# A change to a kernel

A Trainium2 kernel in raw Bass. Each change is traced through the code before it is run; then its result is given, and at the end why.

## The inputs

The reference program's inputs, by name, type and shape:

~~~text
x: float32 [2, 128, 512]
ctx_1024: float32 [2, 2048, 512]
L0_xattn_Wq: float32 [512, 512]
L0_xattn_bq: float32 [512]
L0_xattn_Wk: float32 [512, 512]
L0_xattn_bk: float32 [512]
L0_xattn_Wv: float32 [512, 512]
L0_xattn_bv: float32 [512]
L0_xattn_Wo: float32 [512, 512]
L0_xattn_bo: float32 [512]
L0_attn_W_Q: float32 [512, 512]
L0_attn_W_K: float32 [512, 512]
L0_attn_W_V: float32 [512, 512]
L0_ffn_W_r: float32 [512, 512]
L0_ffn_W_k: float32 [512, 512]
L0_ffn_W_v: float32 [512, 512]
L0_ffn_mu_r: float32 [512]
L0_ffn_mu_k: float32 [512]
~~~

## The kernel

This version passes the check below. Parts that the changes do not touch are left out, as marked.

~~~python
from contextlib import ExitStack
import concourse.bass as bass
from concourse import mybir
F32 = mybir.dt.float32
F32R = mybir.dt.float32r
BF16 = mybir.dt.bfloat16
F16 = mybir.dt.float16
ALU = mybir.AluOpType
ACT = mybir.ActivationFunctionType
AX_X = mybir.AxisListType.X
P = 128
B = 2
LQ = 128
D = 512
KT = D // P
LK = 2048
H = 16
HD = D // H
MT = D // P
HPT = P // HD
CH = 512
NCH = LK // CH
TT = CH // P
NKT = LK // P
UNITS = MT + TT
UB = 2
NSLOT = 4
VC = 3 * HD + 1
SR = 3 * HD
HALF = NKT // 2
FH = HALF * LQ
DF = FH // 2
TG = P // H
NG = LQ // TG
EPS = 1e-5
SCALE = 1.0 / HD ** 0.5
LIFT = 14 * 0.6931471805599453 / SCALE
def perceiver(nc, x, ctx_t, wq, wk, wv, wo, w_q, w_k, w_v, f_r, f_k, f_v, cols, rows, ident, mask, out):
    v_dram = nc.dram_tensor("v_rows", [B, LQ, D], F32, kind="Internal").ap()
    wk_lo_dram = nc.dram_tensor("wk_lo_kept", [P, KT * D], F32, kind="Internal").ap()
    o_dram = nc.dram_tensor("mixed_rows", [B, LQ, D], F32, kind="Internal").ap()
    with ExitStack() as ctx:
        def sem(name):
            return ctx.enter_context(nc.semaphore(name))
        base = (nc.sbuf_base + 31) // 32 * 32
        at = [base]
        def place(name, shape, dt, size=None):
            n = 1
            for s in shape[1:]:
                n *= s
            n *= 2 if dt in (BF16, F16) else 4
            t = nc.alloc_sbuf_tensor_at(name, shape, dt, offset=at[0])
            at[0] += (n + 31) // 32 * 32
            return t
        k_hi = place("k_hi", [P, MT, LK], F32R)
        k_lo = place("k_lo", [P, MT, LK], F32R)
        v_at = at[0]
        v_parts = place("v_parts", [P, NKT, H, VC], BF16)
        w_at = at[0]
# ... lines 60 to 75 left out
        at[0] = both_at + 2 * KT * CH * 4
        p_full = place("p_full", [P, 2, FH], F32)
        at[0] = both_at + 4 * KT * CH * 4
# ... lines 79 to 81 left out
        at[0] = wk_lo_at
        stacks.append(place("k_stack3", [P, LK], F32R))
        at[0] = both_end
        q_stack = place("q_stack", [P, H, LQ], F32R)
        qa = place("qa", [P, B, D], F32)
        r1 = place("r1", [P, 2, D], F32)
        id32 = place("id32", [P, P], F32)
        id_r = place("id_r", [P, P], F32R)
        m_cols = place("m_cols", [P, 2, P], F32R)
        colt = place("colt", [P, 4, KT], F32)
        om = place("om", [P, 2, KT], F32)
        stat = place("stat", [P, 2, 6], F32)
        mv = place("mv", [P, 2, 2], F32)
        std = place("std", [P, 2], F32)
        rstd = place("rstd", [P, 2], F32)
        eps = place("eps", [P, 1], F32)
        pm = place("pm", [P, 4], F32)
        m_q = place("m_q", [P, 1], F32)
        rec = place("rec", [P, 4], F32)
        warm = place("warm", [P, 1], F32)
        assert at[0] <= nc.sbuf_top, (at[0], nc.sbuf_top)
        at[0] = v_at
        w_raw = place("w_raw", [P, 2, KT, D], F32)
        wq_sb = place("wq_sb", [P, KT, D], F32)
        x_in = place("x_in", [P, B, D], F32)
        xn0 = place("xn0", [P, B, D], F32)
        xn0_t = place("xn0_t", [P, KT, B, LQ], F32)
        assert at[0] <= w_at
        at[0] = base
        names = ["wo_sb", "w_v_sb", "w_k_sb", "w_q_sb", "f_k_sb", "f_r_sb", "f_v_sb"]
        wo_sb, w_v_sb, w_k_sb, w_q_sb, f_k_sb, f_r_sb, f_v_sb = [place(n, [P, KT, D], F32) for n in names]
        assert at[0] <= v_at
        at[0] = w_at
        x_res = place("x_res", [P, B, D], F32)
        bias_rows = place("bias_rows", [P, 2, D], F32)
        at[0] = wk_lo_at
        maskt = place("maskt", [P, 4, P], F32)
        vs = place("vs", [P, B, NG, HD], F32)
        at[0] = wk_lo_at + 8192
        xo = place("xo", [P, B, D], F32)
        a_t = place("a_t", [P, B, D], F32)
        x1 = place("x1", [P, B, D], F32)
        xn1 = place("xn1", [P, B, D], F32)
        assert at[0] <= both_at
        xn1_t = place("xn1_t", [P, B, KT, LQ], F32)
        og = place("og", [P, B, NG, HD], F32)
        o2 = place("o2", [P, B, D], F32)
        x2 = place("x2", [P, B, D], F32)
        xn2 = place("xn2", [P, B, D], F32)
        xp_t = place("xp_t", [P, KT, B, LQ + 1], F32)
        prev = place("prev", [P, 2, KT, B, LQ], F32)
        assert at[0] <= both_end
        at[0] = v_at
        g_m = place("g_m", [P, B, NG, P], F32)
        q_t = place("q_t", [HD, B, LQ, H], F32)
        k_t = place("k_t", [HD, B, LQ, H], F32)
        assert at[0] <= w_at
        at[0] = v_at
        xr = place("xr", [P, KT, B, LQ], F32)
        xk = place("xk", [P, KT, B, LQ], F32)
        relu = place("relu", [P, MT, B, LQ], F32)
        ka = place("ka", [P, MT, B, LQ], F32)
        assert at[0] <= w_at
        at[0] = both_end
        gate = place("gate", [P, B, D], F32)
        fin = place("fin", [P, B, D], F32)
        at[0] = base + 7 * 8192
        a_tt = place("a_tt", [P, B, KT, LQ], F32)
        v_sb = place("v_sb", [P, B, D], F32)
        assert at[0] <= v_at
        at[0] = both_end + 8192
        sq = place("sq", [P, B, D], F32)
        sk = place("sk", [P, B, D], F32)
        at[0] = both_end + 8192 + 8192 + 512
        mx = place("mx", [P, B, 48], F32)
        sm = place("sm", [P, B, 48], F32)
        rs = place("rs", [P, B, 48], F32)
        ps = ctx.enter_context(nc.psum_tensor("ps", [P, 8, 512], F32))
        in_x, in_wq, in_wv = sem("in_x"), sem("in_wq"), sem("in_wv")
        in_first = [sem(f"in_first{kt}") for kt in range(KT)]
        first_hi, first_lo = sem("first_hi"), sem("first_lo")
        in_small = sem("in_small")
        in_chunk = sem("in_chunk")
        q_stacked = sem("q_stacked")
        k_stacked = [sem(f"k_stacked{i}") for i in range(NSLOT)]
        wk_lo_kept = sem("wk_lo_kept")
        wk_lo_back = sem("wk_lo_back")
        eps_set = sem("eps_set")
        const_set = sem("const_set")
        ones_set = sem("ones_set")
        zeros_set = sem("zeros_set")
        exp_loaded = sem("exp_loaded")
        w_hi_set, w_lo_set = sem("w_hi_set"), sem("w_lo_set")
        ln_stat, ln_std, ln_out, ln_t, ln_tc = sem("ln_stat"), sem("ln_std"), sem("ln_out"), sem("ln_t"), sem("ln_tc")
        q_mm, q_out = sem("q_mm"), sem("q_out")
        q_hi_set, q_lo_set = sem("q_hi_set"), sem("q_lo_set")
        c_hi_set, c_lo_set = sem("c_hi_set"), sem("c_lo_set")
        unit_mm = sem("unit_mm")
        unit_hi = sem("unit_hi")
        unit_lo = sem("unit_lo")
        v_mid, v_low = sem("v_mid"), sem("v_low")
        s_mm, s_max = sem("s_mm"), sem("s_max")
        m_red, m_hi, m_lo, m_mm, m_row = sem("m_red"), sem("m_hi"), sem("m_lo"), sem("m_mm"), sem("m_row")
        st_mm, p_exp, pv_mm = sem("st_mm"), sem("p_exp"), sem("pv_mm")
        low_dve, low_pool = sem("low_dve"), sem("low_pool")
        acc_read, a_out, dve_chain = sem("acc_read"), sem("a_out"), sem("dve_chain")
        def k_slot(h):
            return stacks[h % NSLOT][:, :]
        def unit_no(b, c, u):
            return (b * NCH + c) * UNITS + u
        def v_units(n):
            return n // UNITS * TT + max(n % UNITS - MT, 0)
        T = {n: sem("t_" + n) for n in (
            "in_w0 in_w1 in_w2 in_w3 in_w4 in_w5 in_w6 in_x in_rows in_mask xo a a_tr a_tc y std ln xn tr tc qkv sub "
            "exp v_sb v_st v_ld soft kt_mm qt_mm q_tc k_tc g_mm g_m o_mm og o_st o_ld x2 ln2 std2 xn2 tr2 zero xp prev mix_k mix_r "
            "k_mm r_mm relu ka gate f_mm fin out om warm").split()}
        block = ctx.enter_context(nc.Block())
        NU = B * NCH * UNITS
        @block.sync
        def _(sp):
            def load_chunk(n):
                if n:
                    sp.wait_ge(c_hi_set, n)
                    sp.wait_ge(c_lo_set, n)
                if n == NCH:
                    sp.wait_ge(st_mm, 2 * (H - NSLOT + 1))
                sp.dma_start(c_raw[:, :, :], ctx_t[n]).then_inc(in_chunk, 16)
# ... lines 209 to 216 left out
            for b in range(B):
# ... lines 218 to 253 left out
                if b == B - 1:
                    sp.dma_start(x_res[:, :, :], x.rearrange("(b p) d -> p b d", p=P)).then_inc(T["in_x"], 16)
                    sp.dma_start(bias_rows[:, :, :], rows).then_inc(T["in_rows"], 16)
                    for i in range(NSLOT):
                        sp.wait_ge(k_stacked[i], 48 * B * H // NSLOT)
                    for i, (t, w) in enumerate(((wo_sb, wo), (w_v_sb, w_v), (w_k_sb, w_k), (w_q_sb, w_q),
                                                (f_k_sb, f_k), (f_r_sb, f_r), (f_v_sb, f_v))):
                        sp.dma_start(t[:, :, :], w).then_inc(T[f"in_w{i}"], 16)
                    sp.wait_ge(st_mm, 2 * B * H)
# ... lines 263 to 278 left out
        def _(pe):
            def x_transposed():
                pe.wait_ge(in_small, 32)
                for t in range(B):
                    pe.wait_ge(ln_out, t + 1)
                    for kt in range(KT):
                        last = pe.transpose(ps[:, 6 + t, kt * P:kt * P + P], xn0[:, t, kt * P:kt * P + P], id32[:, :])
                    last.then_inc(ln_t, 1)
            def project_q():
                pe.wait_ge(in_wq, 16)
                pe.wait_ge(ln_tc, B)
                for m in range(MT):
                    for kt in range(KT):
                        last = pe.matmul(ps[:, (0, 1, 6, 7)[m], 0:B * LQ], wq_sb[:, kt, m * P:m * P + P],
                                         xn0_t[:, kt, :, :].rearrange("p b q -> p (b q)"), start=kt == 0, stop=kt == KT - 1)
                    last.then_inc(q_mm, 1)
            def product(b, c, u, i, kt):
                n, s = unit_no(b, c, u), c % 2
                wh, xh = ((0, 0), (0, 1), (1, 0))[i]
                if u >= MT:
                    lhs = (c_lo if xh else c_hi)[:, s, kt, (u - MT) * P:(u - MT) * P + P]
                    rhs = (wv_lo if wh else wv_hi)[:, kt, :]
                else:
                    lhs = (wk_lo if wh else wk_hi)[:, kt, u * P:u * P + P]
                    rhs = (c_lo if xh else c_hi)[:, s, kt, :]
                return pe.matmul(ps[:, UB + n % 4, :], lhs, rhs, start=i == 0 and kt == 0, stop=i == 2 and kt == KT - 1)
            def project(b, c, u):
                n = unit_no(b, c, u)
                pe.wait_ge(unit_lo, n - 3)
                for i in range(3):
# ... lines 309 to 314 left out
                    for kt in range(KT):
                        last = product(b, c, u, i, kt)
                last.then_inc(unit_mm, 1)
            def project_first():
                for kt in range(KT):
# ... lines 320 to 329 left out
                for u in range(MT):
                    for i in (1, 2):
                        for kt in range(KT):
                            last = product(0, 0, u, i, kt)
                    last.then_inc(unit_mm, 1)
            def project_ahead(b, u):
                pe.wait_ge(c_hi_set, b * NCH + 1)
                pe.wait_ge(c_lo_set, b * NCH + 1)
                pe.wait_ge(p_exp, 4 * H * b - (2 if u == 0 else 0))
                for v in (u, u + 1):
                    for i in range(2):
                        for kt in range(KT):
                            product(b, 0, v, i, kt)
            def project_rest(b, u):
                pe.wait_ge(wk_lo_back, 16)
                for kt in range(KT):
                    last = product(b, 0, u, 2, kt)
                last.then_inc(unit_mm, 1)
            def scores(b, h, pair):
                g = b * H + h
# ... lines 350 to 361 left out
            def max_row(b, h):
                g = b * H + h
                pe.wait_ge(m_lo, g + 1)
                if g:
                    pe.wait_ge(m_row, g)
                pe.matmul(ps[:, 7, 0:P], m_cols[:, g % 2, :], id_r[:, :], start=True, stop=True).then_inc(m_mm, 1)
            def scores_t(b, h, i):
                g = b * H + h
                x_ = 2 * g + i
                if i == 0:
                    pe.wait_ge(m_row, g + 1)
                if x_ >= 2:
                    pe.wait_ge(p_exp, 2 * (x_ - 1))
                for k in range(HALF):
                    kt = i * HALF + k
                    last = pe.matmul(ps[:, 2 + 2 * (x_ % 2) + k // 4, (k % 4) * LQ:(k % 4) * LQ + LQ],
                                     k_slot(h)[:, kt * P:kt * P + P], q_stack[:, h, :], start=True, stop=True)
                last.then_inc(st_mm, 1)
            def weighted(b, h, i):
                g = b * H + h
# ... lines 382 to 388 left out
                for k in range(HALF):
                    kt = i * HALF + k
                    pe.matmul(ps[:, 6, col:col + VC], p_hi[:, x_ % 3, k * LQ:k * LQ + LQ],
                              v_parts[:, kt, h, :], start=kt == 0, stop=False)
                    last = pe.matmul(ps[:, 6, col + HD:col + VC], p_lo[:, x_ % 3, k * LQ:k * LQ + LQ],
                                     v_parts[:, kt, h, HD:VC], start=False, stop=kt == NKT - 1)
                last.then_inc(pv_mm, 1)
            for b in range(B):
                for c in range(NCH):
# ... lines 398 to 416 left out
                pe.wait_ge(unit_lo, (b + 1) * NCH * UNITS - 2)
                scores_t(b, 0, 0)
                scores(b, 1, 1)
                pe.wait_ge(unit_lo, (b + 1) * NCH * UNITS)
                scores_t(b, 0, 1)
                scores(b, 2, 0)
                max_row(b, 1)
                scores(b, 2, 1)
                pe.wait_ge(v_low, (b + 1) * NCH * TT)
                pe.wait_ge(const_set, 1)
                for h in range(1, H):
                    for i in range(2):
                        scores_t(b, h, i)
                        if h + 2 < H:
                            scores(b, h + 2, i)
                        if i == 0 and h + 1 < H:
                            max_row(b, h + 1)
                        weighted(b, h - 1, i)
                for i in range(2):
                    if b < B - 1:
                        project_ahead(b + 1, 2 * i)
                    weighted(b, H - 1, i)
            def gemm(o, lhs, rhs):
                for kt in range(KT):
                    last = pe.matmul(o, lhs(kt), rhs(kt), start=kt == 0, stop=kt == KT - 1)
                return last
            def transposes(t, src, done):
                for kt in range(KT):
                    last = pe.transpose(ps[:, t, kt * P:kt * P + P], src[:, t, kt * P:kt * P + P], id32[:, :])
                last.then_inc(done, 1)
            def mixing_transposes(t, src, bank, done):
                for m in range(MT):
                    last = pe.transpose(ps[:, bank, m * P:m * P + P], src[:, t, m * P:m * P + P], id32[:, :])
                last.then_inc(done, 1)
            def qkv(t, i):
                pe.wait_ge(T[f"in_w{1 + i}"], 16)
                w = (w_v_sb, w_k_sb, w_q_sb)[i]
                gemm(ps[:, (4 + 3 * t + i) % 8, :], lambda kt: xn1_t[:, t, kt, :], lambda kt: w[:, kt, :]).then_inc(T["qkv"], 1)
            def head_products(t):
                pe.wait_ge(T["q_tc"], 4 * t + 4)
                pe.wait_ge(T["k_tc"], 4 * t + 4)
                for i in range(NG // 4):
                    n = t * (NG // 4) + i
                    if n >= 2:
                        pe.wait_ge(T["g_m"], n - 1)
                    for j in range(4):
                        g = 4 * i + j
                        last = pe.matmul(ps[:, 5 + n % 2, j * P:j * P + P],
                                         k_t[:, t, g * TG:(g + 1) * TG, :].rearrange("p t h -> p (t h)"),
                                         q_t[:, t, g * TG:(g + 1) * TG, :].rearrange("p t h -> p (t h)"),
                                         start=True, stop=True)
                    last.then_inc(T["g_mm"], 1)
            def mixed(t):
                pe.wait_ge(T["v_ld"], 16 * (t + 1))
                pe.wait_ge(T["g_m"], (t + 1) * (NG // 4))
                for g in range(NG):
                    last = pe.matmul(ps[:, (4, 7)[t], g * HD:(g + 1) * HD], g_m[:, t, g, :], vs[:, t, g, :], start=True, stop=True)
                last.then_inc(T["o_mm"], 1)
            def second_transposed(t):
                pe.wait_ge(T["xn2"], t + 1)
                transposes(t, xn2, T["tr2"])
            def channel_mix(t):
                pe.wait_ge(T["mix_k"], KT * (t + 1))
                pe.wait_ge(T["in_w4"], 16)
                for m in range(MT):
                    last = gemm(ps[:, 2 + t, m * LQ:m * LQ + LQ], lambda kt: f_k_sb[:, kt, m * P:m * P + P], lambda kt: xk[:, kt, t, :])
                last.then_inc(T["k_mm"], 1)
                pe.wait_ge(T["in_w5"], 16)
                pe.wait_ge(T["mix_r"], KT * (t + 1))
                gemm(ps[:, (4, 7)[t], :], lambda kt: xr[:, kt, t, :], lambda kt: f_r_sb[:, kt, :]).then_inc(T["r_mm"], 1)
                if t == 0:
                    second_transposed(1)
                pe.wait_ge(T["in_w6"], 16)
                pe.wait_ge(T["ka"], t + 1)
                gemm(ps[:, 5 + t, :], lambda kt: ka[:, kt, t, :], lambda kt: f_v_sb[:, kt, :]).then_inc(T["f_mm"], 1)
            pe.wait_ge(s_max, 4 * B * H)
            for t in range(B):
                pe.wait_ge(T["a"], t + 1)
                transposes(t, a_t, T["a_tr"])
            pe.wait_ge(T["in_w0"], 16)
            for t in range(B):
                pe.wait_ge(T["a_tc"], t + 1)
                gemm(ps[:, 2 + t, :], lambda kt: a_tt[:, t, kt, :], lambda kt: wo_sb[:, kt, :]).then_inc(T["y"], 1)
            for t in range(B):
                pe.wait_ge(T["xn"], t + 1)
                transposes(t, xn1, T["tr"])
                pe.wait_ge(T["tc"], t + 1)
                for i in range(3 - t):
                    qkv(t, i)
            for t in range(B):
                pe.wait_ge(T["soft"], 2 * t + 1)
                mixing_transposes(t, sk, 3, T["kt_mm"])
                pe.wait_ge(T["soft"], 2 * t + 2)
                mixing_transposes(t, sq, 2, T["qt_mm"])
                if t == 0:
                    qkv(1, 2)
                    head_products(0)
            mixed(0)
            head_products(1)
            mixed(1)
            second_transposed(0)
            channel_mix(0)
            channel_mix(1)
        @block.scalar
        def _(act):
            def chunk_hi(n):
                act.wait_ge(in_chunk, 16 * n)
                if n % NCH >= 2:
                    act.wait_ge(unit_mm, (n - 1) * UNITS)
                elif n >= NCH:
                    act.wait_ge(low_dve, n // NCH * H)
                    act.wait_ge(low_pool, 2 * (n // NCH * H))
                act.activation(c_hi[:, n % 2, :, :], c_raw[:, :, :], ACT.Copy).then_inc(c_hi_set, 1)
            def x_std():
                act.wait_ge(eps_set, 1)
                for t in range(B):
                    act.wait_ge(ln_stat, t + 1)
                    act.activation(std[:, t:t + 1], mv[:, t, 1:2], ACT.Sqrt, bias=eps[:, :]).then_inc(ln_std, 1)
            def x_transposed():
                for t in range(B):
                    act.wait_ge(ln_t, t + 1)
                    act.activation(xn0_t[:, :, t, :], ps[:, 6 + t, :].rearrange("p (k q) -> p k q", k=KT), ACT.Copy).then_inc(ln_tc, 1)
            def project_q():
                for m in range(MT):
                    act.wait_ge(q_mm, m + 1)
                    act.activation(qa[:, :, m * P:m * P + P],
                                   ps[:, (0, 1, 6, 7)[m], 0:B * LQ].rearrange("p (b q) -> p b q", b=B),
                                   ACT.Identity, bias=colt[:, 0, m:m + 1]).then_inc(q_out, 1)
                act.wait_ge(q_out, MT)
            def q_high(b):
                if b:
                    act.wait_ge(pv_mm, 2 * H * b)
                act.activation(q_hi[:, :], qa[:, b, :], ACT.Copy).then_inc(q_hi_set, 1)
            def v_middle(n):
                v = v_units(n)
                act.wait_ge(unit_lo, n + 1)
                act.activation(v_parts[:, v % NKT, :, 2 * HD:3 * HD],
                               r1[:, v % 2, :].rearrange("p (h e) -> p h e", h=H), ACT.Copy).then_inc(v_mid, 1)
            def exps(g, i):
                x_ = 2 * g + i
                act.wait_ge(st_mm, x_ + 1)
                src = ps[:, 2 + 2 * (x_ % 2):4 + 2 * (x_ % 2), :].rearrange("p b c -> p (b c)")
                if g:
                    if i == 0:
                        act.wait_ge(low_dve, g)
                    act.wait_ge(low_pool, x_ - 1)
                act.activation(p_full[:, x_ % 2, :], src, ACT.Exp, scale=SCALE).then_inc(p_exp, 1)
                if x_ >= 3:
                    act.wait_ge(pv_mm, x_ - 2)
                act.activation(p_hi[:, x_ % 3, :], src, ACT.Exp, scale=SCALE).then_inc(p_exp, 1)
            def max_row(b, h):
                g = b * H + h
                act.wait_ge(m_mm, g + 1)
                act.activation(q_stack[SR:P, h, :], ps[SR:P, 7, 0:LQ], ACT.Copy).then_inc(m_row, 1)
            for kt in range(KT):
                act.wait_ge(in_first[kt], 32)
                act.activation(wk_hi[:, kt, :], w_raw[:, 0, kt, :], ACT.Copy).then_inc(first_hi if kt < KT - 1 else w_hi_set, 1)
                act.activation(c_hi[:, 0, kt, :], c_raw[:, kt, :], ACT.Copy).then_inc(first_hi if kt < KT - 1 else c_hi_set, 1)
            act.wait_ge(in_wv, 16)
            act.activation(wv_hi[:, :, :], w_raw[:, 1, :, :], ACT.Copy).then_inc(w_hi_set, 1)
            x_std()
            act.wait_ge(in_small, 32)
            for b in range(B):
                if b:
                    q_high(b)
                for c in range(NCH):
                    for u in range(UNITS):
# ... lines 584 to 591 left out
                        if u >= MT:
                            if n == MT:
                                act.wait_ge(w_lo_set, 2)
                            act.activation(v_parts[:, c * TT + u - MT, :, HD:2 * HD],
                                           ps[:, UB + n % 4, :].rearrange("p (h e) -> p h e", h=H), ACT.Copy).then_inc(unit_hi, 1)
                            if u > MT:
                                v_middle(n - 1)
# ... lines 599 to 608 left out
                        if u == 1 and c + 1 < NCH:
                            chunk_hi(b * NCH + c + 1)
                exps(b * H, 0)
                max_row(b, 1)
                exps(b * H, 1)
                for h in range(1, H):
                    exps(b * H + h, 0)
                    if h + 1 < H:
                        max_row(b, h + 1)
                    exps(b * H + h, 1)
            warmed = [B]
            def load_table(func):
                act.wait_ge(exp_loaded, warmed[0])
                act.activation(warm[:, :], eps[:, :], func).then_inc(exp_loaded, 1)
                warmed[0] += 1
            def layer_std(t, stat_done, done):
                act.wait_ge(stat_done, t + 1)
                act.activation(std[:, t:t + 1], mv[:, t, 1:2], ACT.Sqrt, bias=eps[:, :]).then_inc(done, 1)
            def key_query_exp(t, i):
                act.wait_ge(T["sub"], 2 * t + i + 1)
                s_ = (sk, sq)[i]
                act.activation(s_[:, t, :], s_[:, t, :], ACT.Exp).then_inc(T["exp"], 1)
            def v_out(t):
                act.wait_ge(T["qkv"], 3 * t + 1)
                act.activation(v_sb[:, t, :], ps[:, 4 + 3 * t, :], ACT.Copy).then_inc(T["v_sb"], 1)
            def query_rows(t):
                act.wait_ge(T["qt_mm"], t + 1)
                for j in range(HPT):
                    act.activation(q_t[:, t, :, :].rearrange("p q (m j) -> p j m q", j=HPT)[:, j, :, :],
                                   ps[HD * j:HD * j + HD, 2, :].rearrange("p (m q) -> p m q", m=MT), ACT.Copy).then_inc(T["q_tc"], 1)
            def mixed_out(t):
                act.wait_ge(T["o_mm"], t + 1)
                act.activation(og[:, t, :, :].rearrange("p g e -> p (g e)"), ps[:, (4, 7)[t], :], ACT.Copy).then_inc(T["og"], 1)
            def positive(t):
                act.wait_ge(T["k_mm"], t + 1)
                act.activation(relu[:, :, t, :], ps[:, 2 + t, :].rearrange("p (m q) -> p m q", m=MT), ACT.Relu).then_inc(T["relu"], 1)
            load_table(ACT.Sqrt)
            for t in range(B):
                act.wait_ge(T["a_tr"], t + 1)
                act.activation(a_tt[:, t, :, :].rearrange("p k q -> p (k q)"), ps[:, t, :], ACT.Copy).then_inc(T["a_tc"], 1)
            for t in range(B):
                layer_std(t, T["ln"], T["std"])
                if t == B - 1:
                    load_table(ACT.Exp)
                act.wait_ge(T["tr"], t + 1)
                act.activation(xn1_t[:, t, :, :].rearrange("p k q -> p (k q)"), ps[:, t, :], ACT.Copy).then_inc(T["tc"], 1)
            v_out(0)
            key_query_exp(0, 0)
            key_query_exp(0, 1)
            v_out(1)
            key_query_exp(1, 0)
            query_rows(0)
            key_query_exp(1, 1)
            load_table(ACT.Sqrt)
            query_rows(1)
            mixed_out(0)
            layer_std(0, T["ln2"], T["std2"])
            mixed_out(1)
            act.wait_ge(T["zero"], 1)
            act.wait_ge(T["om"], 1)
            for t in range(B):
                if t:
                    layer_std(t, T["ln2"], T["std2"])
                    load_table(ACT.Sigmoid)
                    positive(0)
                act.wait_ge(T["tr2"], t + 1)
                act.activation(xp_t[:, :, t, 1:LQ + 1], ps[:, t, :].rearrange("p (k q) -> p k q", k=KT), ACT.Copy).then_inc(T["xp"], 1)
                act.wait_ge(T["xp"], t + 1)
                for i in (1, 0):
                    for kt in range(KT):
                        act.activation(prev[:, i, kt, t, :], xp_t[:, kt, t, 0:LQ], ACT.Copy, scale=om[:, i, kt:kt + 1]).then_inc(T["prev"], 1)
            for t in range(B):
                if t:
                    positive(t)
                act.wait_ge(T["r_mm"], t + 1)
                act.activation(gate[:, t, :], ps[:, (4, 7)[t], :], ACT.Sigmoid).then_inc(T["gate"], 1)
        @block.vector
        def _(dve):
            chain = [0]
            def link(ins):
                chain[0] += 1
                ins.then_inc(dve_chain, 1)
                dve.wait_ge(dve_chain, chain[0])
            dve.memset(eps[:, :], EPS).then_inc(eps_set, 1)
            def chunk_lo(n):
                dve.wait_ge(c_hi_set, n + 1)
                if n // NCH and n % NCH == 0:
                    dve.wait_ge(st_mm, 2 * (n // NCH * H - NSLOT + 3))
                elif n // NCH and n % NCH == 1:
                    dve.wait_ge(pv_mm, 2 * H * (n // NCH))
                dve.tensor_tensor(c_lo[:, n % 2, :, :], c_raw[:, :, :], c_hi[:, n % 2, :, :].bitcast(F32),
                                  ALU.subtract).then_inc(c_lo_set, 1)
            def x_norm():
                dve.wait_ge(in_x, 16)
                for t in range(B):
                    link(dve.bn_stats(stat[:, t, :], x_in[:, t, :]))
                    dve.bn_aggr(mv[:, t, :], stat[:, t, :]).then_inc(ln_stat, 1)
                dve.wait_ge(ln_stat, B)
                for t in range(B):
                    dve.wait_ge(ln_std, t + 1)
                    link(dve.reciprocal(rstd[:, t:t + 1], std[:, t:t + 1]))
                    dve.tensor_scalar(xn0[:, t, :], x_in[:, t, :], mv[:, t, 0:1], rstd[:, t:t + 1],
                                      ALU.subtract, ALU.mult).then_inc(ln_out, 1)
                dve.wait_ge(in_small, 32)
                link(dve.tensor_copy(id_r[:, :], id32[:, :]))
            def next_chunk_hi(b):
                n = (b + 1) * NCH
                dve.wait_ge(in_chunk, 16 * n)
                dve.wait_ge(st_mm, 2 * ((b + 1) * H - NSLOT + 2))
                dve.tensor_copy(c_hi[:, 0, :, :], c_raw[:, :, :]).then_inc(c_hi_set, 1)
            def q_low(b):
                dve.wait_ge(q_hi_set, b + 1)
                dve.tensor_tensor(q_lo[:, :], qa[:, b, :], q_hi[:, :].bitcast(F32), ALU.subtract).then_inc(q_lo_set, 1)
            def maxima(b, h, pair):
                g = b * H + h
                if g and pair == 0:
                    dve.wait_ge(m_lo, g)
                for i in (2 * pair, 2 * pair + 1):
                    dve.wait_ge(s_mm, 4 * g + i + 1)
                    dve.tensor_reduce(pm[:, i:i + 1], ps[:, (4 * g + i) % 2, :], AX_X, ALU.max).then_inc(s_max, 1)
            def maximum(b, h):
                g = b * H + h
                dve.wait_ge(s_max, 4 * g + 4)
                dve.tensor_reduce(m_q[:, :], pm[:, :], AX_X, ALU.max).then_inc(m_red, 1)
                dve.wait_ge(m_red, g + 1)
                if g >= 2:
                    dve.wait_ge(m_mm, g - 1)
                dve.tensor_scalar(m_cols[:, g % 2, SR:SR + 1], m_q[:, :], -1.0, LIFT, ALU.mult, ALU.add).then_inc(m_hi, 1)
                dve.tensor_scalar(pm[:, 0:1], m_q[:, :], -1.0, LIFT, ALU.mult, ALU.add).then_inc(m_hi, 1)
                dve.wait_ge(m_hi, 2 * g + 2)
                dve.tensor_tensor(m_cols[:, g % 2, SR + 1:SR + 2], pm[:, 0:1],
                                  m_cols[:, g % 2, SR:SR + 1].bitcast(F32), ALU.subtract).then_inc(m_lo, 1)
            def lows(b, h):
                x_ = 2 * (b * H + h)
                dve.wait_ge(p_exp, 2 * (x_ + 1))
                if x_ >= 3:
                    dve.wait_ge(pv_mm, x_ - 2)
                dve.tensor_tensor(p_lo[:, x_ % 3, 0:DF], p_full[:, 0, 0:DF], p_hi[:, x_ % 3, 0:DF], ALU.subtract).then_inc(low_dve, 1)
            def gather(b, m):
                k = b * MT + m
                dve.wait_ge(pv_mm, 2 * HPT * (k + 1))
                acc = ps[:, 6, 0:HPT * VC].rearrange("p (j c) -> p j c", j=HPT)
                dst = qa[:, b, m * P:m * P + P].rearrange("p (j e) -> p j e", j=HPT)
                dve.tensor_reduce(dst, acc[:, :, 0:3 * HD].rearrange("p j (c e) -> p j e c", c=3), AX_X, ALU.add).then_inc(acc_read, 1)
                dve.reciprocal(rec[:, :], acc[:, :, VC - 1]).then_inc(acc_read, 1)
            def weigh(b, m):
                k = b * MT + m
                dve.wait_ge(acc_read, 2 * (k + 1))
                dst = qa[:, b, m * P:m * P + P].rearrange("p (j e) -> p j e", j=HPT)
                dve.tensor_tensor(dst, dst, rec[:, :].unsqueeze(2).to_broadcast([P, HPT, HD]), ALU.mult).then_inc(a_out, 1)
                dve.wait_ge(a_out, k + 1)
# ... lines 760 to 813 left out
                    if b < B - 1 and h == H - 2:
                        next_chunk_hi(b)
                    if b < B - 1 and h == H - 1:
                        chunk_lo((b + 1) * NCH)
            gather(B - 1, MT - 1)
            weigh(B - 1, MT - 1)
            dve.wait_ge(T["in_rows"], 16)
            for t in range(B):
                dve.tensor_tensor(a_t[:, t, :], qa[:, t, :], bias_rows[:, 0, :], ALU.add).then_inc(T["a"], 1)
            def layernorm(t, src, dst, stat_done, std_done, out_done):
                link(dve.bn_stats(stat[:, t, :], src[:, t, :]))
                dve.bn_aggr(mv[:, t, :], stat[:, t, :]).then_inc(stat_done, 1)
                dve.wait_ge(stat_done, t + 1)
                dve.wait_ge(std_done, t + 1)
                link(dve.reciprocal(rstd[:, t:t + 1], std[:, t:t + 1]))
                dve.tensor_scalar(dst[:, t, :], src[:, t, :], mv[:, t, 0:1], rstd[:, t:t + 1],
                                  ALU.subtract, ALU.mult).then_inc(out_done, 1)
            def groups(t, i):
                bank = (4 + 3 * t + 1 + i) % 8
                pattern = ("p (h e) -> p e h", "p (h e) -> p h e")[i]
                c = (slice(0, HD), slice(HD, HD + H))[i]
                return ps[:, bank, :].rearrange(pattern, h=H), (sk, sq)[i][:, t, :].rearrange(pattern, h=H), c
            def spread(a, n):
                return a.unsqueeze(2).to_broadcast([P, a.shape[1], n])
            def less_maximum(t, i):
                dve.wait_ge(T["qkv"], 3 * t + i + 2)
                src, dst, c = groups(t, i)
                link(dve.tensor_reduce(mx[:, t, c], src, AX_X, ALU.max))
                dve.tensor_tensor(dst, src, spread(mx[:, t, c], src.shape[2]), ALU.subtract).then_inc(T["sub"], 1)
            def by_sum(t, i):
                dve.wait_ge(T["exp"], 2 * t + i + 1)
                src, dst, c = groups(t, i)
                link(dve.tensor_reduce(sm[:, t, c], dst, AX_X, ALU.add))
                link(dve.reciprocal(rs[:, t, c], sm[:, t, c]))
                dve.tensor_tensor(dst, dst, spread(rs[:, t, c], dst.shape[2]), ALU.mult).then_inc(T["soft"], 1)
            def key_rows(t):
                dve.wait_ge(T["kt_mm"], t + 1)
                for j in range(HPT):
                    dve.tensor_copy(k_t[:, t, :, :].rearrange("p q (m j) -> p j m q", j=HPT)[:, j, :, :],
                                    ps[HD * j:HD * j + HD, 3, :].rearrange("p (m q) -> p m q", m=MT)).then_inc(T["k_tc"], 1)
            def masked(t, i):
                n = t * (NG // 4) + i
                dve.wait_ge(T["g_mm"], n + 1)
                dve.tensor_tensor(g_m[:, t, 4 * i:4 * i + 4, :].rearrange("p g c -> p (g c)"), ps[:, 5 + n % 2, :],
                                  maskt[:, :, :].rearrange("p g c -> p (g c)"), ALU.mult).then_inc(T["g_m"], 1)
            def second_residual(t):
                dve.wait_ge(T["o_ld"], 16 * (t + 1))
                dve.tensor_tensor(x2[:, t, :], x1[:, t, :], o2[:, t, :], ALU.add).then_inc(T["x2"], 1)
                dve.wait_ge(T["x2"], t + 1)
                layernorm(t, x2, xn2, T["ln2"], T["std2"], T["xn2"])
            def token_shift(t):
                dve.wait_ge(T["xp"], t + 1)
                dve.wait_ge(T["o_mm"], B)
                for n, (i, dst, done) in enumerate(((1, xk, T["mix_k"]), (0, xr, T["mix_r"]))):
                    for kt in range(KT):
                        dve.wait_ge(T["prev"], (2 * t + n) * KT + kt + 1)
                        dve.scalar_tensor_tensor(dst[:, kt, t, :], xp_t[:, kt, t, 1:LQ + 1], colt[:, 2 + i, kt:kt + 1],
                                                 prev[:, i, kt, t, :], ALU.mult, ALU.add).then_inc(done, 1)
            def squared_relu(t):
                dve.wait_ge(T["relu"], t + 1)
                dve.tensor_tensor(ka[:, :, t, :], relu[:, :, t, :], relu[:, :, t, :], ALU.mult).then_inc(T["ka"], 1)
            def final(t):
                dve.wait_ge(T["gate"], t + 1)
                dve.wait_ge(T["f_mm"], t + 1)
                link(dve.tensor_tensor(fin[:, t, :], ps[:, 5 + t, :], gate[:, t, :], ALU.mult))
                dve.tensor_tensor(fin[:, t, :], fin[:, t, :], x2[:, t, :], ALU.add).then_inc(T["fin"], 1)
            dve.wait_ge(T["xo"], 2)
            for t in range(B):
                dve.wait_ge(T["y"], t + 1)
                link(dve.tensor_tensor(x1[:, t, :], ps[:, 2 + t, :], xo[:, t, :], ALU.add))
                layernorm(t, x1, xn1, T["ln"], T["std"], T["xn"])
            dve.wait_ge(m_mm, B * H)
            for t, i in ((0, 0), (0, 1), (1, 0)):
                less_maximum(t, i)
                by_sum(t, i)
            key_rows(0)
            dve.wait_ge(T["in_mask"], 16)
            less_maximum(1, 1)
            masked(0, 0)
            masked(0, 1)
            by_sum(1, 1)
            masked(0, 2)
            masked(0, 3)
            key_rows(1)
            for i in range(NG // 4):
                masked(1, i)
            second_residual(0)
            token_shift(0)
            second_residual(1)
            squared_relu(0)
            token_shift(1)
            final(0)
            squared_relu(1)
            final(1)
        @block.gpsimd
        def _(pool):
            def v_lowest(n):
                v = v_units(n)
                pool.wait_ge(v_mid, v + 1)
                pool.tensor_tensor(v_parts[:, v % NKT, :, 0:HD], r1[:, v % 2, :].rearrange("p (h e) -> p h e", h=H),
                                   v_parts[:, v % NKT, :, 2 * HD:3 * HD], ALU.subtract).then_inc(v_low, 1)
            def ones(b, i):
                pool.memset(k_slot(i)[SR:P, :].bitcast(F32), 1.0).then_inc(ones_set, 1)
                pool.wait_ge(ones_set, NSLOT * b + i + 1)
            for b in range(B):
                for c in range(NCH):
                    if c == 1:
                        if b:
                            pool.wait_ge(st_mm, 2 * H * b)
                        else:
                            pool.wait_ge(T["om"], 1)
                        pool.wait_ge(v_low, v_units(unit_no(b, c, 0)))
                        pool.memset(q_stack[SR:P, :, :].bitcast(F32), 0.0).then_inc(zeros_set, 1)
                        pool.wait_ge(zeros_set, b + 1)
                    if c == NCH - 1:
                        pool.wait_ge(c_lo_set, (b + 1) * NCH)
                        pool.wait_ge(unit_mm, unit_no(b, c, 0))
                        pool.wait_ge(v_low, v_units(unit_no(b, c, 0)))
                        for i in range(NSLOT - 1):
                            ones(b, i)
                        pool.wait_ge(wk_lo_kept, 16)
                        pool.wait_ge(unit_mm, unit_no(b, c, MT))
                        ones(b, NSLOT - 1)
                    for u in range(MT, UNITS):
                        v_lowest(unit_no(b, c, u))
                    if b == 0 and c == 0:
                        pool.wait_ge(q_mm, MT)
                        pool.wait_ge(v_low, TT)
                        pool.memset(v_parts[:, :, :, VC - 1], 1.0).then_inc(const_set, 1)
                        pool.memset(m_cols[:, :, :].bitcast(F32), 0.0).then_inc(const_set, 1)
                        pool.wait_ge(in_small, 32)
                        pool.tensor_scalar(om[:, :, :], colt[:, 2:4, :], -1.0, 1.0, ALU.mult, ALU.add).then_inc(T["om"], 1)
                for h in range(H):
                    for i, first in ((0, DF), (1, 0)):
                        x_ = 2 * (b * H + h) + i
                        pool.wait_ge(p_exp, 2 * (x_ + 1))
                        if x_ >= 3:
                            pool.wait_ge(pv_mm, x_ - 2)
                        pool.tensor_tensor(p_lo[:, x_ % 3, first:FH], p_full[:, i, first:FH], p_hi[:, x_ % 3, first:FH],
                                           ALU.subtract).then_inc(low_pool, 1)
            pool.wait_ge(T["in_x"], 16)
            pool.wait_ge(T["in_rows"], 16)
            for t in range(B):
                pool.tensor_tensor(xo[:, t, :], x_res[:, t, :], bias_rows[:, 1, :], ALU.add).then_inc(T["xo"], 1)
            pool.wait_ge(pv_mm, 2 * B * H)
            pool.memset(xp_t[:, :, :, 0:1], 0.0).then_inc(T["zero"], 1)
def kernel(**inputs):
    import numpy as np
# ... lines 962 to 964 left out
    def tiles(w):
        return np.ascontiguousarray(w.reshape(KT, P, D).transpose(1, 0, 2))
    def col(v):
        return v.reshape(KT, P).T
# ... lines 969 to 984 left out
    for name, v in data.items():
        v = np.ascontiguousarray(v)
        arrays[f"in_{name}"] = v
        args.append(nc.dram_tensor(f"in_{name}", v.shape, F32, kind="ExternalInput").ap())
    out = nc.dram_tensor("out", [B * LQ, D], F32, kind="ExternalOutput").ap()
# ... lines 990 to 993 left out
~~~

## The check

Each version is built for the chip and then run in the instruction-level simulator with its race detector on. The run must end, and the outputs must be finite and agree with the reference within bounds. A version can fail by a data race, a semaphore race, a deadlock, NaN or inf, wrong values, a read of memory that it has not written, or a refusal by the build. The simulator fills memory that was never written with NaN and refuses most reads of bytes that still belong to an earlier tile.

## Change 1, to the kernel above

~~~diff
--- before.py
+++ after.py
@@ -136,7 +136,7 @@
         q_t = place("q_t", [HD, B, LQ, H], F32)
         k_t = place("k_t", [HD, B, LQ, H], F32)
         assert at[0] <= w_at
-        at[0] = v_at
+        at[0] = v_at + B * NG * P * 4
         xr = place("xr", [P, KT, B, LQ], F32)
         xk = place("xk", [P, KT, B, LQ], F32)
         relu = place("relu", [P, MT, B, LQ], F32)
@@ -466,26 +466,34 @@
                                          q_t[:, t, g * TG:(g + 1) * TG, :].rearrange("p t h -> p (t h)"),
                                          start=True, stop=True)
                     last.then_inc(T["g_mm"], 1)
-            def mixed(t):
+            def mixed(t, between):
                 pe.wait_ge(T["v_ld"], 16 * (t + 1))
                 pe.wait_ge(T["g_m"], (t + 1) * (NG // 4))
                 for g in range(NG):
                     last = pe.matmul(ps[:, (4, 7)[t], g * HD:(g + 1) * HD], g_m[:, t, g, :], vs[:, t, g, :], start=True, stop=True)
-                last.then_inc(T["o_mm"], 1)
+                    if g == NG - 1:
+                        last.then_inc(T["o_mm"], 1)
+                    between(g)
+            def last_queries(g):
+                if g % 4 == 3:
+                    kt = g // 4
+                    mm = pe.matmul(ps[:, 1, :], xn1_t[:, 1, kt, :], w_q_sb[:, kt, :], start=kt == 0, stop=kt == KT - 1)
+                    if kt == KT - 1:
+                        mm.then_inc(T["qkv"], 1)
+            def mix_keys(t, n):
+                m, kt = n // KT, n % KT
+                mm = pe.matmul(ps[:, 2 + t, m * LQ:m * LQ + LQ], f_k_sb[:, kt, m * P:m * P + P], xk[:, kt, t, :],
+                               start=kt == 0, stop=kt == KT - 1)
+                if n == MT * KT - 1:
+                    mm.then_inc(T["k_mm"], 1)
             def second_transposed(t):
                 pe.wait_ge(T["xn2"], t + 1)
                 transposes(t, xn2, T["tr2"])
-            def channel_mix(t):
-                pe.wait_ge(T["mix_k"], KT * (t + 1))
-                pe.wait_ge(T["in_w4"], 16)
-                for m in range(MT):
-                    last = gemm(ps[:, 2 + t, m * LQ:m * LQ + LQ], lambda kt: f_k_sb[:, kt, m * P:m * P + P], lambda kt: xk[:, kt, t, :])
-                last.then_inc(T["k_mm"], 1)
+            def channel_gate(t):
                 pe.wait_ge(T["in_w5"], 16)
                 pe.wait_ge(T["mix_r"], KT * (t + 1))
                 gemm(ps[:, (4, 7)[t], :], lambda kt: xr[:, kt, t, :], lambda kt: f_r_sb[:, kt, :]).then_inc(T["r_mm"], 1)
-                if t == 0:
-                    second_transposed(1)
+            def channel_values(t):
                 pe.wait_ge(T["in_w6"], 16)
                 pe.wait_ge(T["ka"], t + 1)
                 gemm(ps[:, 5 + t, :], lambda kt: ka[:, kt, t, :], lambda kt: f_v_sb[:, kt, :]).then_inc(T["f_mm"], 1)
@@ -501,22 +509,33 @@
                 pe.wait_ge(T["xn"], t + 1)
                 transposes(t, xn1, T["tr"])
                 pe.wait_ge(T["tc"], t + 1)
-                for i in range(3 - t):
+                for i in range((3, 1)[t]):
                     qkv(t, i)
-            for t in range(B):
-                pe.wait_ge(T["soft"], 2 * t + 1)
-                mixing_transposes(t, sk, 3, T["kt_mm"])
-                pe.wait_ge(T["soft"], 2 * t + 2)
-                mixing_transposes(t, sq, 2, T["qt_mm"])
-                if t == 0:
-                    qkv(1, 2)
-                    head_products(0)
-            mixed(0)
+            pe.wait_ge(T["soft"], 1)
+            mixing_transposes(0, sk, 3, T["kt_mm"])
+            pe.wait_ge(T["soft"], 2)
+            mixing_transposes(0, sq, 2, T["qt_mm"])
+            qkv(1, 1)
+            head_products(0)
+            pe.wait_ge(T["in_w3"], 16)
+            mixed(0, last_queries)
+            pe.wait_ge(T["soft"], 3)
+            mixing_transposes(1, sk, 3, T["kt_mm"])
+            pe.wait_ge(T["soft"], 4)
+            mixing_transposes(1, sq, 2, T["qt_mm"])
             head_products(1)
-            mixed(1)
             second_transposed(0)
-            channel_mix(0)
-            channel_mix(1)
+            pe.wait_ge(T["in_w4"], 16)
+            pe.wait_ge(T["mix_k"], KT)
+            mixed(1, lambda g: mix_keys(0, g))
+            channel_gate(0)
+            channel_values(0)
+            second_transposed(1)
+            pe.wait_ge(T["mix_k"], KT * B)
+            for n in range(MT * KT):
+                mix_keys(1, n)
+            channel_gate(1)
+            channel_values(1)
         @block.scalar
         def _(act):
             def chunk_hi(n):
@@ -658,14 +677,25 @@
             v_out(1)
             key_query_exp(1, 0)
             query_rows(0)
+            mixed_out(0)
             key_query_exp(1, 1)
             load_table(ACT.Sqrt)
             query_rows(1)
-            mixed_out(0)
-            layer_std(0, T["ln2"], T["std2"])
-            mixed_out(1)
             act.wait_ge(T["zero"], 1)
             act.wait_ge(T["om"], 1)
+            for t in range(B):
+                layer_std(t, T["ln2"], T["std2"])
+                if t:
+                    load_table(ACT.Sigmoid)
+                act.wait_ge(T["tr2"], t + 1)
+                act.activation(xp_t[:, :, t, 1:LQ + 1], ps[:, t, :].rearrange("p (k q) -> p k q", k=KT), ACT.Copy).then_inc(T["xp"], 1)
+                act.wait_ge(T["xp"], t + 1)
+                for i in (1, 0):
+                    for kt in range(KT):
+                        act.activation(prev[:, i, kt, t, :], xp_t[:, kt, t, 0:LQ], ACT.Copy, scale=om[:, i, kt:kt + 1]).then_inc(T["prev"], 1)
+                if t == 0:
+                    mixed_out(1)
+                    positive(0)
             for t in range(B):
                 if t:
                     layer_std(t, T["ln2"], T["std2"])
@@ -863,7 +893,7 @@
                 layernorm(t, x2, xn2, T["ln2"], T["std2"], T["xn2"])
             def token_shift(t):
                 dve.wait_ge(T["xp"], t + 1)
-                dve.wait_ge(T["o_mm"], B)
+                dve.wait_ge(T["g_mm"], B * NG // 4)
                 for n, (i, dst, done) in enumerate(((1, xk, T["mix_k"]), (0, xr, T["mix_r"]))):
                     for kt in range(KT):
                         dve.wait_ge(T["prev"], (2 * t + n) * KT + kt + 1)
@@ -883,24 +913,24 @@
                 link(dve.tensor_tensor(x1[:, t, :], ps[:, 2 + t, :], xo[:, t, :], ALU.add))
                 layernorm(t, x1, xn1, T["ln"], T["std"], T["xn"])
             dve.wait_ge(m_mm, B * H)
-            for t, i in ((0, 0), (0, 1), (1, 0)):
-                less_maximum(t, i)
-                by_sum(t, i)
+            for i in range(2):
+                less_maximum(0, i)
+                by_sum(0, i)
             key_rows(0)
+            less_maximum(1, 0)
+            by_sum(1, 0)
             dve.wait_ge(T["in_mask"], 16)
+            for i in range(NG // 4):
+                masked(0, i)
             less_maximum(1, 1)
-            masked(0, 0)
-            masked(0, 1)
             by_sum(1, 1)
-            masked(0, 2)
-            masked(0, 3)
             key_rows(1)
             for i in range(NG // 4):
                 masked(1, i)
             second_residual(0)
             token_shift(0)
+            squared_relu(0)
             second_residual(1)
-            squared_relu(0)
             token_shift(1)
             final(0)
             squared_relu(1)
~~~

### Trace

1. The diff, hunk by hunk.
 - `at[0] = v_at + B * NG * P * 4` moves xr, xk, relu and ka.
 - PE helpers: `mixed(t, between)` interleaves other matmuls. `last_queries` writes bank 1 and `mix_keys` writes banks 2 and 3. `channel_mix` splits into `channel_gate` and `channel_values`.
 - PE main order: qkv(1,1) and qkv(1,2) move later, the transposes for t=1 follow mixed(0), and second_transposed(1) follows channel_values(0).
 - ACT: `mixed_out(0)` moves up, and a loop over t is added with std, xp, prev, `mixed_out(1)` and `positive(0)`. The hunk ends with `for t in range(B):` / `if t:` / `layer_std(...)` as context.
 - DVE `token_shift`: the wait on o_mm becomes `g_mm` at `B * NG // 4`.
 - DVE main order: softmax, masked and squared_relu calls are reordered.

2. Layout. NG = 16, so the shift is 2*16*128*4 = 16384 bytes, which is exactly g_m. Each of xr, xk, relu and ka takes 4*2*128*4 = 4096 bytes, 16384 in all. They therefore cover q_t (16384 bytes) and end where k_t starts, below w_at because k_t passed the same assert. The last read of q_t is head_products(1), whose eighth `g_mm` increment is what the new wait asks for (8). g_m no longer lies under xk, so mixed(1) may still read it. This closes.

3. PE order up to mixed(0). Do the qkv counts still match? The issue order is (0,0),(0,1),(0,2),(1,0),(1,1),(1,2), so the counts are 1 to 6. less_maximum(1,0) waits for 5 and less_maximum(1,1) for 6; v_out(1) waits for 4. qkv(1,1) comes after soft >= 2, which needs only t=0 work, so there is no cycle. ACT's key_query_exp(1,0) waits for sub 3, which needs count 5, and PE reaches that before head_products(0) asks for q_tc 4. `last_queries` fires at g = 3, 7, 11, 15 with kt = 0..3 and increments at kt = 3. Bank 1 was last read at tc 2, which PE waited for before qkv(1,0). The mixed(0) group uses bank 4, so the two groups share no bank.

4. PE after that. mixing_transposes(1) reuses banks 3 and 2; head_products(0) waited for k_tc 4 and q_tc 4, so the readers are finished. mix_keys(0,·) writes bank 2 after head_products(1) waited for q_tc 8; mix_keys(1,·) writes bank 3 after k_tc 8. n runs 0 to 15 with g, and n = 15 increments k_mm. channel_values(0) writes bank 5 after mixed(1) waited for g_m 8. channel_gate(1) writes bank 7 after xn2 2, which needs o2 for t=1 and so mixed_out(1); the SP lines between are left out. Nothing fails here.

5. Does the new pipeline turn over? ACT's first loop at t=0 waits ln2 1 (mixed_out(0) was issued before it), then tr2 1 from second_transposed(0), then writes prev 1 to 8. DVE token_shift(0) gives mix_k 4, and PE runs mixed(1) with mix_keys(0). ACT then takes o_mm 2 and k_mm 1, and `positive(0)` makes relu 1. squared_relu(0) makes ka 1, PE runs channel_values(0) and second_transposed(1), and ACT's t=1 waits on ln2 2 and tr2 2. There is no cycle.

6. Does the old ACT loop still exist? The ACT hunk counts 14 old lines and 25 new ones: 11 context, 3 removed, 14 added. The three trailing context lines are the head of the old loop. The next hunk starts at -863/+893, an offset of 30, equal to 19 + 11, so nothing between was removed. The old loop therefore stays and runs after the new one: xp_t, prev, load_table(Sigmoid), std and positive(0) all happen a second time.

7. Second loop, t=0. `act.wait_ge(T["tr2"], t + 1)` is already met. Its rewrite of xp_t for t=0 follows tr2 2, which PE issued after waiting mix_r 4 and ka 1, so DVE's reads for t=0 are finished. Next, `act.wait_ge(T["xp"], t + 1)` asks for 1 while xp already counts 2, so it no longer waits for the third write. The `prev` copies read `xp_t[:, kt, t, 0:LQ]` directly behind the write of the same bytes, with nothing held between. For SBUF written and read back on one engine, the Trainium skill's Vector page reports stale reads without a semaphore, a ScalarE accumulator case among them; this ordering is unprotected.

8. Second loop, t=1. Does anything order it against DVE's token_shift(1)? After xp 2 and prev 9 to 16 from the first loop, DVE reads `xp_t[:, kt, 1, 1:LQ + 1]` and `prev[:, i, kt, 1, :]`. ACT waits ln2 2 (met), load_table, `positive(0)` on k_mm 1 (met) and tr2 2 (met), then writes xp_t for t=1 and prev for t=1 again. None of those waits comes from mix_k or mix_r at 8. A write by ACT and a read by DVE on the same bytes are thus unordered. The same numbers would be written, but it remains a race.

9. relu count. The first loop makes relu 1, the second loop's `positive(0)` makes 2, and `positive(1)` in the last loop makes 3. `squared_relu(1)` waits `T["relu"], t + 1`, which is 2, so it is met by the duplicate. DVE's final(0) before it waits gate 1 and f_mm 1. ACT issues gate(0), then positive(1) waits for k_mm 2. DVE may read relu for t=1 before or while positive(1) writes it, with no edge between. Those bytes then hold former v_parts or q_t data, so ka for t=1 could also be wrong. This is a second, independent cross-engine race.

10. Is there a hang from the extra passes? Every wait in the old loop is already met, the load_table chain counts its own increments, and no wait uses an exact value. The run does not block. Values written by the duplicates would be the same except for relu at t=1.

11. Weighing. The moved PE and DVE work traces clean. The leftover ACT loop rewrites xp_t and prev under token_shift(1), reads xp_t behind an already met wait, and lets squared_relu(1) pass before positive(1). These are missing orderings on every schedule, and the race detector should meet them before any comparison of outputs. Wrong values come second. The forecast is a data race.

Verdict before the run: it fails with a data race (chance of passing: 3 in 100).

### Result

The version failed with a data race.

~~~text
RaceCondition: Single-core race (core 0)
READ(xp_t_110) without proper synchronization with prior op WRITE(xp_t_110) which is Activation instruction #331, but this READ is only synchronized with Activation instructions through #322.
Prior Instruction I-4363 : ACT Activation wait:S[t_tr2]>=1 out=[dt.float32@xp_t_110_set+1:[[1032, 128], [258, 4], [1, 128]]] in=[dt.float32@ps_set:[[4096, 128], [1, 512]], 0, 1, 0] func=ActivationFunctionType.Copy  update:S[t_xp]++1
Current Instruction I-4365 : ACT Activation wait:S[t_xp]>=1 out=[dt.float32@prev_111_set+1024:[[2048, 128], [1, 128]]] in=[dt.float32@xp_t_110_set:[[1032, 128], [1, 128]], 0, dt.float32@om_75_set+4:[[8, 128], [1, 1]], 0] func=ActivationFunctionType.Copy  update:S[t_prev]++1
~~~

## Trying a fix

Steps 6 and 7 found this fault: Activation #331, the READ's I-4365 and the WRITE's I-4363 belong to the leftover loop, where `xp` at 1 is already met. Deleting that loop also removes the races of steps 8 and 9; a higher count would keep those.

~~~diff
--- before.py
+++ after.py
@@ -699,15 +699,4 @@
             for t in range(B):
                 if t:
-                    layer_std(t, T["ln2"], T["std2"])
-                    load_table(ACT.Sigmoid)
-                    positive(0)
-                act.wait_ge(T["tr2"], t + 1)
-                act.activation(xp_t[:, :, t, 1:LQ + 1], ps[:, t, :].rearrange("p (k q) -> p k q", k=KT), ACT.Copy).then_inc(T["xp"], 1)
-                act.wait_ge(T["xp"], t + 1)
-                for i in (1, 0):
-                    for kt in range(KT):
-                        act.activation(prev[:, i, kt, t, :], xp_t[:, kt, t, 0:LQ], ACT.Copy, scale=om[:, i, kt:kt + 1]).then_inc(T["prev"], 1)
-            for t in range(B):
-                if t:
                     positive(t)
                 act.wait_ge(T["r_mm"], t + 1)
~~~

One loop now makes xp 2, prev 16 and relu 1, so each wait counts a single write and `squared_relu(1)` waits for `positive(1)`. The interleaved order has no cycle: `mixed_out(1)` and `positive(0)` follow the prev copies that PE's `mixed(1)` needs through `mix_k`. The shifted tiles cover q_t and no longer g_m, behind g_mm 8. The remaining risk is a second fault hidden by the first, perhaps in the omitted SP lines. A pass is likely. Chance of passing: 90 in 100.

The patched version passed the check.

The run confirms that the printed order passes once a single loop is left; the patched version was not run on a chip. The deletion cures the fault: the repeated writes and the stale wait are gone, and nothing is merely serialised. It gives up no overlap and no part of the change, since the new loop does that work. That the interleaved order has no cycle rests in part on the omitted SP lines, which feed `v_ld` and `o_ld`; for those lines only the run speaks. That the races of steps 8 and 9 left with the loop follows from the counts; neither was run alone.

## Why change 1 failed

The message itself points to the deciding rule: on ACT, a read after a write on the same engine needs a wait that covers that write or an explicit drain between the two. Before the change the loop ran once, so the wait on `T["xp"]` could be met only by the write just in front of it. On a chip the reported pair would probably store the same numbers, but the duplicate `positive(0)` may give wrong values through `squared_relu(1)` (not run).

The trace in hindsight. The forecast of a data race was right. Step 6 decided it, by counting hunk lines to show that the old loop stays; step 7 named the reported pair. The races of steps 8 and 9 follow from the printed counts, but no run reported them; in the patched version relu reaches 2 only at `positive(1)`. Step 10's "except for relu at t=1" is false: no duplicate writes relu at t=1, only `positive(1)` does; what may come out wrong is ka at t=1, as step 9 says.

To carry over. When a loop is moved by adding a copy, check with the hunk's line counts that the old copy is gone, since a wait for a count that was already reached does not order the read behind it after the repeated write.
